# Filler matmuls ahead of the attention projection in the front phase's tensor-engine stream

A Trainium2 kernel in raw Bass, reviewed for correctness before it was run.

## The reference

~~~python
import numpy as np
import jax
import jax.numpy as jnp
def _softmax(x, axis=-1):
    return jax.nn.softmax(x, axis=axis)
def _gelu(x):
    return jax.nn.gelu(x, approximate=True)
def _silu(x):
    return jax.nn.silu(x)
def _sigmoid(x):
    return jax.nn.sigmoid(x)
def _layernorm(x, axis=-1, eps=1e-05):
    m = jnp.mean(x, axis=axis, keepdims=True)
    v = jnp.var(x, axis=axis, keepdims=True)
    return (x - m) / jnp.sqrt(v + eps)
def _scatter_add(tgt, idx, src, axis=0):
    return tgt.at[idx].add(src)
def _segment_sum(src, seg, n):
    return jax.ops.segment_sum(src, seg, n)
kernel_name = 'mk_conv_attn_hybrid_d2_conv_nhwc768_r4_b21587'
def setup_inputs(seed: int=0):
    np.random.seed(seed)
    _w = jnp.asarray
    def _rec_inputs():
        import jax
        import jax.numpy as jnp
        _gk = jax.random.key(seed)
        x = -4.65e-05 + 0.9999 * jax.random.normal(jax.random.fold_in(_gk, 1), (16, 16, 16, 192), jnp.float32)
        return x
    x = _rec_inputs()
    def _L0_conv_setup():
        import jax, jax.numpy as jnp
        import numpy as np
        RATE = 0.25
        def _low_mask(w, h):
            line = int((w * h * RATE) ** 0.5 // 2)
            m = np.zeros((w, h), dtype=np.float32)
            m[w // 2 - line:w // 2 + line, h // 2 - line:h // 2 + line] = 1.0
            return jnp.asarray(m)
        def fft_low(x):
            xb = jnp.transpose(x, (0, 3, 2, 1))
            w, h = (xb.shape[-2], xb.shape[-1])
            mask = _low_mask(w, h)
            fft = jnp.fft.fftshift(jnp.fft.fft2(xb, norm='forward'), axes=(-2, -1))
            fft = fft * mask
            inv = jnp.fft.ifft2(jnp.fft.ifftshift(fft, axes=(-2, -1)), norm='forward').real
            inv = jnp.abs(inv)
            return jnp.transpose(inv, (0, 3, 2, 1))
        key = jax.random.key(seed)
        k_x, k_w1, k_b1, k_w2, k_b2 = jax.random.split(key, 5)
        B, H, W, C = (16, 16, 16, 192)
        Dh = int(C * 0.25)
        s1 = 1.0 / np.sqrt(C)
        s2 = 1.0 / np.sqrt(Dh)
        return {'x': jax.random.normal(k_x, (B, H, W, C), dtype=jnp.float32), 'W1': jax.random.uniform(k_w1, (Dh, C), jnp.float32, -s1, s1), 'b1': jax.random.uniform(k_b1, (Dh,), jnp.float32, -s1, s1), 'W2': jax.random.uniform(k_w2, (C, Dh), jnp.float32, -s2, s2), 'b2': jax.random.uniform(k_b2, (C,), jnp.float32, -s2, s2)}
    _L0_conv_all = _L0_conv_setup()
    _L0_conv_in = {k: v for k, v in _L0_conv_all.items() if k in ('W1', 'b1', 'W2', 'b2')}
    del _L0_conv_all
    def _L1_attn_setup():
        import jax, jax.numpy as jnp
        import numpy as np
        B, S, H_DIM = (8, 2048, 192)
        N_HEADS = 12
        HEAD_DIM = H_DIM // N_HEADS
        def rotate_half(x):
            x1, x2 = jnp.split(x, 2, axis=-1)
            return jnp.concatenate((-x2, x1), axis=-1)
        def rotary_emb(seq_len, dim, dtype):
            inv_freq = 1.0 / 10000.0 ** (jnp.arange(0, dim, 2, dtype=jnp.float32) / dim)
            seq = jnp.arange(seq_len, dtype=jnp.float32)
            freqs = jnp.einsum('i,j->ij', seq, inv_freq)
            emb = jnp.concatenate((freqs, freqs), axis=-1)
            return emb[None, :, None, :].astype(dtype)
        key = jax.random.key(seed)
        ks = jax.random.split(key, 7)
        sq = 1.0 / np.sqrt(H_DIM)
        return {'x': jax.random.normal(ks[0], (B, S, H_DIM), dtype=jnp.float32), 'Wq': jax.random.normal(ks[1], (H_DIM, H_DIM), dtype=jnp.float32) * sq, 'bq': jax.random.normal(ks[2], (H_DIM,), dtype=jnp.float32) * 0.02, 'Wk': jax.random.normal(ks[3], (H_DIM, HEAD_DIM), dtype=jnp.float32) * sq, 'bk': jax.random.normal(ks[4], (HEAD_DIM,), dtype=jnp.float32) * 0.02, 'Wv': jax.random.normal(ks[5], (H_DIM, HEAD_DIM), dtype=jnp.float32) * sq, 'bv': jax.random.normal(ks[6], (HEAD_DIM,), dtype=jnp.float32) * 0.02}
    _L1_attn_all = _L1_attn_setup()
    _L1_attn_in = {k: v for k, v in _L1_attn_all.items() if k in ('Wq', 'bq', 'Wk', 'bk', 'Wv', 'bv')}
    del _L1_attn_all
    def _L1_ffn_setup():
        import jax, jax.numpy as jnp
        import numpy as np
        K = 2
        key = jax.random.key(seed)
        ks = jax.random.split(key, 5)
        B, T, D, E, H = (2, 512, 192, 8, 384)
        x = jax.random.normal(ks[0], (B, T, D), dtype=jnp.float32)
        gate_w = jax.random.normal(ks[1], (E, D), dtype=jnp.float32) * (1.0 / np.sqrt(D))
        gate_bank = jax.random.normal(ks[2], (E, D, H), dtype=jnp.float32) * (1.0 / np.sqrt(D))
        up_bank = jax.random.normal(ks[3], (E, D, H), dtype=jnp.float32) * (1.0 / np.sqrt(D))
        down_bank = jax.random.normal(ks[4], (E, H, D), dtype=jnp.float32) * (1.0 / np.sqrt(H))
        return {'x': x, 'gate_w': gate_w, 'gate_bank': gate_bank, 'up_bank': up_bank, 'down_bank': down_bank}
    _L1_ffn_all = _L1_ffn_setup()
    _L1_ffn_in = {k: v for k, v in _L1_ffn_all.items() if k in ('gate_w', 'gate_bank', 'up_bank', 'down_bank')}
    del _L1_ffn_all
    return {'x': x, 'L0_conv_W1': _L0_conv_in['W1'], 'L0_conv_b1': _L0_conv_in['b1'], 'L0_conv_W2': _L0_conv_in['W2'], 'L0_conv_b2': _L0_conv_in['b2'], 'L1_attn_Wq': _L1_attn_in['Wq'], 'L1_attn_bq': _L1_attn_in['bq'], 'L1_attn_Wk': _L1_attn_in['Wk'], 'L1_attn_bk': _L1_attn_in['bk'], 'L1_attn_Wv': _L1_attn_in['Wv'], 'L1_attn_bv': _L1_attn_in['bv'], 'L1_ffn_gate_w': _L1_ffn_in['gate_w'], 'L1_ffn_gate_bank': _L1_ffn_in['gate_bank'], 'L1_ffn_up_bank': _L1_ffn_in['up_bank'], 'L1_ffn_down_bank': _L1_ffn_in['down_bank']}
def reference(x, L0_conv_W1, L0_conv_b1, L0_conv_W2, L0_conv_b2, L1_attn_Wq, L1_attn_bq, L1_attn_Wk, L1_attn_bk, L1_attn_Wv, L1_attn_bv, L1_ffn_gate_w, L1_ffn_gate_bank, L1_ffn_up_bank, L1_ffn_down_bank):
    import jax
    import jax.numpy as jnp
    def _L0_conv_ref(x, W1, b1, W2, b2):
        import jax, jax.numpy as jnp
        import numpy as np
        RATE = 0.25
        def _low_mask(w, h):
            line = int((w * h * RATE) ** 0.5 // 2)
            m = np.zeros((w, h), dtype=np.float32)
            m[w // 2 - line:w // 2 + line, h // 2 - line:h // 2 + line] = 1.0
            return jnp.asarray(m)
        def fft_low(x):
            xb = jnp.transpose(x, (0, 3, 2, 1))
            w, h = (xb.shape[-2], xb.shape[-1])
            mask = _low_mask(w, h)
            fft = jnp.fft.fftshift(jnp.fft.fft2(xb, norm='forward'), axes=(-2, -1))
            fft = fft * mask
            inv = jnp.fft.ifft2(jnp.fft.ifftshift(fft, axes=(-2, -1)), norm='forward').real
            inv = jnp.abs(inv)
            return jnp.transpose(inv, (0, 3, 2, 1))
        xs = jnp.einsum('bhwc,dc->bhwd', x, W1) + b1
        xs = jax.nn.gelu(xs, approximate=False)
        xs = fft_low(xs)
        xs = jnp.einsum('bhwd,cd->bhwc', xs, W2) + b2
        return x + xs
    def _L1_attn_ref(x, Wq, bq, Wk, bk, Wv, bv):
        import jax, jax.numpy as jnp
        import numpy as np
        B, S, H_DIM = (8, 2048, 192)
        N_HEADS = 12
        HEAD_DIM = H_DIM // N_HEADS
        def rotate_half(x):
            x1, x2 = jnp.split(x, 2, axis=-1)
            return jnp.concatenate((-x2, x1), axis=-1)
        def rotary_emb(seq_len, dim, dtype):
            inv_freq = 1.0 / 10000.0 ** (jnp.arange(0, dim, 2, dtype=jnp.float32) / dim)
            seq = jnp.arange(seq_len, dtype=jnp.float32)
            freqs = jnp.einsum('i,j->ij', seq, inv_freq)
            emb = jnp.concatenate((freqs, freqs), axis=-1)
            return emb[None, :, None, :].astype(dtype)
        b, s, _ = x.shape
        q = (x @ Wq + bq).reshape(b, s, N_HEADS, HEAD_DIM)
        k = (x @ Wk + bk).reshape(b, s, 1, HEAD_DIM)
        v = (x @ Wv + bv).reshape(b, s, 1, HEAD_DIM)
        k = jnp.broadcast_to(k, (b, s, N_HEADS, HEAD_DIM))
        v = jnp.broadcast_to(v, (b, s, N_HEADS, HEAD_DIM))
        pos = rotary_emb(s, HEAD_DIM, x.dtype)
        cos, sin = (jnp.cos(pos), jnp.sin(pos))
        q = q * cos + rotate_half(q) * sin
        k = k * cos + rotate_half(k) * sin
        scale = HEAD_DIM ** (-0.5)
        attn = jnp.einsum('bsid,bsjd->bsij', q, k) * scale
        attn = jax.nn.softmax(attn, axis=-1)
        out = jnp.einsum('bsij,bsjd->bsid', attn, v)
        return out.reshape(b, s, N_HEADS * HEAD_DIM)
    def _L1_ffn_ref(x, gate_w, gate_bank, up_bank, down_bank):
        import jax, jax.numpy as jnp
        import numpy as np
        K = 2
        logits = jnp.einsum('btd,ed->bte', x, gate_w)
        probs = jax.nn.softmax(logits, axis=-1)
        selected_probs, selected_idx = jax.lax.top_k(probs, K)
        selected_probs = selected_probs / (jnp.sum(selected_probs, axis=-1, keepdims=True) + 1e-08)
        a = jnp.einsum('btd,edh->bteh', x, gate_bank)
        u = jnp.einsum('btd,edh->bteh', x, up_bank)
        h = jax.nn.silu(a) * u
        y_all = jnp.einsum('bteh,ehd->bted', h, down_bank)
        y_sel = jnp.take_along_axis(y_all, selected_idx[..., None], axis=2)
        y = jnp.sum(y_sel * selected_probs[..., None], axis=2)
        return y
    def _gn(v, G=32, eps=1e-05):
        B_, H_, W_, C_ = v.shape
        g = v.reshape(B_, H_, W_, G, C_ // G)
        m = jnp.mean(g, axis=(1, 2, 4), keepdims=True)
        s = jnp.var(g, axis=(1, 2, 4), keepdims=True)
        return ((g - m) / jnp.sqrt(s + eps)).reshape(v.shape)
    def _ln_c(v, eps=1e-06):
        m = jnp.mean(v, axis=-1, keepdims=True)
        s = jnp.var(v, axis=-1, keepdims=True)
        return (v - m) / jnp.sqrt(s + eps)
    def _ln_t(v, eps=1e-05):
        m = jnp.mean(v, axis=-1, keepdims=True)
        s = jnp.var(v, axis=-1, keepdims=True)
        return (v - m) / jnp.sqrt(s + eps)
    def _to_tokens(v):
        B_, H_, W_, C_ = v.shape
        return v.reshape(B_, H_ * W_, C_)
    def _from_tokens(t, like):
        return t.reshape(like.shape)
    x = _L0_conv_ref(x, L0_conv_W1, L0_conv_b1, L0_conv_W2, L0_conv_b2)
    t = _to_tokens(x)
    t = t + _L1_attn_ref(_ln_t(t), L1_attn_Wq, L1_attn_bq, L1_attn_Wk, L1_attn_bk, L1_attn_Wv, L1_attn_bv)
    t = t + _L1_ffn_ref(_ln_t(t), L1_ffn_gate_w, L1_ffn_gate_bank, L1_ffn_up_bank, L1_ffn_down_bank)
    x = _from_tokens(t, x)
    return x
_drawn_inputs = setup_inputs
def setup_inputs(seed=0):
    import zlib
    import numpy as np
    out = dict(_drawn_inputs(seed))
    spreads = {}
    factors = {}
    for name, (base, spread) in spreads.items():
        noise = np.random.default_rng([zlib.crc32(name.encode()), seed]).standard_normal(out[name].shape)
        drawn = base * np.exp(spread * noise) if base else spread * noise
        out[name] = jnp.asarray(drawn.astype(out[name].dtype))
    for name, factor in factors.items():
        out[name] = (out[name] * factor).astype(out[name].dtype)
    return out
~~~

## The kernel before

This version passed the check below.

Parts that the change does not touch are left out, as marked.

~~~python
import math
from contextlib import ExitStack
import concourse.bass as bass
from concourse import mybir
F32 = mybir.dt.float32
F32R = mybir.dt.float32r
I32 = mybir.dt.int32
ALU = mybir.AluOpType
ACT = mybir.ActivationFunctionType
AX = mybir.AxisListType
P = 128
IMAGES, SIDE, C = 16, 16, 192
SEQ = SIDE * SIDE
TOKENS = IMAGES * SEQ
DH = 48
DP = 64
CB = C - P
XC = C + 2
HEADS, HD = 12, 16
QW = C + 24 + HD
EXPERTS, HID = 8, 384
TILES = TOKENS // P
QT = 4
QUADS = TILES // QT
HT, HR = 2, 4
LAG = 3
LAG_OUT = LAG + 1
RING = 2
XR = 12
AHEAD = 7
AT_ONCE = 3
YR = XR
SR = PADS = 4
TILES_USED = 2 * TOKENS // P + EXPERTS - 1
TILES_MAX = -(-TILES_USED // XR) * XR
GC = C + CB
ROW = GC + 8
EARLY = (QUADS - 2) * QT
DOWN_AT = {2: (0,), 3: (1, 2), 4: (3, 4), 5: (5, 6), 6: (7,)}
EPS = 1e-5
WARM = 4
ROUTE_APART = (5, 7)
SCALE = HD ** -0.5
def quad(i, s):
    return RING * i + s
def turned(i, r):
    return i + r // RING, r % RING
def made(n):
    return n + 1 + RING
def freed(n):
    return n + 1
def bcast(ap, axis, n):
    v = ap.unsqueeze(axis)
    shape = list(v.shape)
    shape[axis] = n
    return v.broadcast_to(shape)
def program(nc, x, xT, w1, w2, lowpass, wqkv, cos, sin, gate, wgu, down, tri, ident, iotas, ytab, out):
    rows = nc.dram_tensor("rows", [TOKENS + P, ROW], F32)
    row_tiles = rows[0:TOKENS, :].rearrange("(t p) c -> p t c", p=P)
    with ExitStack() as whole:
        def keep(name, shape, dt=F32):
            return whole.enter_context(nc.sbuf_tensor(name, shape, dt))
        with ExitStack() as over:
            def place(name, shape, dt=F32):
                return over.enter_context(nc.sbuf_tensor(name, shape, dt))
            early = [place("w1a", [P, P]), place("w1b", [CB + 1, P]), place("w2s", [P, C]), place("lp", [P, 2, SEQ]),
                     place("g", [P, RING, 2, 2, DP]), place("g_hi", [P, RING, 2, 2, DP], F32R),
                     place("g_lo", [P, RING, 2, 2, DP], F32R), place("yt", [P, RING, SEQ]),
                     place("yt_hl", [P, RING, 2, SEQ], F32R), place("lp_hi", [P, 2, SEQ], F32R),
                     place("lp_lo", [P, 2, SEQ], F32R), place("w2_hi", [P, C], F32R), place("w2_lo", [P, C], F32R)]
            used = 2 * P + 3 * C + 12 * SEQ + 3 * RING * 4 * DP
            place("room_a", [P, EXPERTS * 6 * C - used + EXPERTS * 2 * HID - TOKENS])
            early.append(place("xta", [P, TOKENS]))
            place("room_b", [P, EXPERTS * 2 * HID - TOKENS])
            early.append(place("xtb", [CB + 1, TOKENS]))
        wd = keep("wd", [P, EXPERTS, 2, 3 * C], F32R)
        wa_hi = keep("wa_hi", [P, EXPERTS, 2 * HID], F32R)
        wb_hi = keep("wb_hi", [P, EXPERTS, 2 * HID], F32R)
        w_lo = keep("w_lo", [P, EXPERTS, 2, 2 * HID], F32R)
        eye = keep("eye", [P, P])
        idx_map = keep("idx_map", [P, TILES_MAX, 2], I32)
        tile_exp = keep("tile_exp", [P, TILES_MAX], I32)
        switch = keep("switch", [P, TILES_MAX], I32)
        xs = keep("xs", [P, TILES, XC])
        shift, rstd = keep("shift", [P, TILES]), keep("rstd", [P, TILES])
        lg = keep("lg", [P, TILES, EXPERTS])
        wqa, wqb = keep("wqa", [P, QW]), keep("wqb", [CB + 2, QW])
        gate_w = keep("gate_w", [P, 6 * EXPERTS])
        cos_t, sin_t = keep("cos_t", [P, QT, 24]), keep("sin_t", [P, QT, 24])
        rope = [(dst[:, 2 * h:2 * h + 2, :], src.rearrange("(h p) d -> p h d", p=P))
                for dst, src in ((cos_t, cos), (sin_t, sin)) for h in range(2)]
        scattered = [whole.enter_context(nc.semaphore(f"scattered{s}")) for s in range(SR)]
        with ExitStack() as middle:
            choice = [middle.enter_context(nc.sbuf_tensor(n, [P, TILES, EXPERTS], F32)) for n in ("pr", "m1", "m2", "both", "gates", "desc")]
            front_phase(nc, early, xs, shift, rstd, eye, wa_hi, wb_hi, w_lo, wd, wqa, wqb, cos_t, sin_t, gate_w, lg, choice, rows, row_tiles,
                        x, xT, w1, w2, lowpass, wgu, down, ytab, ident, wqkv, gate, rope, iotas[1], out)
            routing_phase(nc, lg, choice, tri, iotas, row_tiles, idx_map, tile_exp, switch, out, scattered)
        expert_phase(nc, eye, rows, out, wa_hi, wb_hi, w_lo, wd, idx_map, tile_exp, switch, scattered)
class Scope:
    def __init__(self, nc, stack, phase):
        self.nc, self.stack, self.phase = nc, stack, phase
    def sb(self, name, shape, dt=F32):
        return self.stack.enter_context(self.nc.sbuf_tensor(f"{self.phase}_{name}", shape, dt))
    def ps(self, name, shape):
        return self.stack.enter_context(self.nc.psum_tensor(f"{self.phase}_{name}", shape, F32))
    def sem(self, name):
        return self.stack.enter_context(self.nc.semaphore(f"{self.phase}_{name}"))
def front_phase(nc, early, xs, shift, rstd, eye, wa_hi, wb_hi, w_lo, wd, wqa, wqb, cos_t, sin_t, gate_w, lg, choice, rows, row_tiles,
                x, xT, w1, w2, lowpass, wgu, down, ytab, ident, wqkv, gate, rope, desc_table, out):
    pr, desc = choice[0], choice[5]
    wa_lo, wb_lo = w_lo[:, :, 0, :], w_lo[:, :, 1, :]
    last = QUADS - 1
    with ExitStack() as stack:
        a = Scope(nc, stack, "front")
        w1a, w1b, w2s, lp, g, g_hi, g_lo, yt, yt_hl, lp_hi, lp_lo, w2_hi, w2_lo, xta, xtb = (v[:] for v in early)
        y_bias, half = a.sb("y_bias", [P, 1]), a.sb("half", [P, 1])
        sel = a.sb("sel", [P, CB + 1])
        xr = a.sb("xr", [P, RING, QT, C])
        xa, xb = a.sb("xa", [P, RING, QT * P]), a.sb("xb", [CB + 2, RING, QT * P])
        ra = a.sb("ra", [P, RING, 6 * P])
        kv, pv = a.sb("kv", [P, RING, QT, QW - C]), a.sb("pv", [P, QT, C])
        same, turned = a.sb("same", [P, QT, HD]), a.sb("turned", [P, QT, HD])
        ka, kb, kk = a.sb("ka", [P, QT, HD]), a.sb("kb", [P, QT, HD]), a.sb("kk", [P, RING, QT, HD])
        prod = a.sb("prod", [P, QT, HEADS, HD])
        score, diff = a.sb("score", [P, RING, QT * HEADS]), a.sb("diff", [P, RING, QT * HEADS])
        ex, den = a.sb("ex", [P, RING, QT * HEADS]), a.sb("den", [P, RING, QT * HEADS])
        rec, wt = a.sb("rec", [P, RING, QT * HEADS]), a.sb("wt", [P, RING, QT * HEADS])
        stats, mv = a.sb("stats", [P, RING, QT, 6]), a.sb("mv", [P, RING, QT, 2])
        vtmp, minus = a.sb("vtmp", [P, RING, QT]), a.sb("minus", [P, RING, QT])
        zero = a.sb("zero", [P, ROW])
        ps_w1, ps_f = a.ps("ps_w1", [P, RING, 512]), a.ps("ps_f", [P, RING, 512])
        ps_c = a.ps("ps_c", [P, RING, 2, 512])
        ps_a, ps_b = ps_w1[:, 0], ps_w1[0:CB + 2, 1]
        def route_banks(q):
            banks = ps_w1 if q in ROUTE_APART else ps_f
            return banks[:, 0], banks[:, 1]
        ps_q = ps_c
        wide, bias_row, bias_rest, w2_filled, filled = a.sem("wide"), a.sem("bias_row"), a.sem("bias_rest"), a.sem("w2_filled"), a.sem("filled")
        w1_in, consts_in, wq_in, rope_in, tables_in, desc_in = (a.sem(n) for n in ("w1_in", "consts_in", "wq_in", "rope_in", "tables_in", "desc_in"))
        xt_in = [a.sem(f"xt_in{q}") for q in range(QUADS)]
        x_in = [a.sem(f"x_in{q}") for q in range(QUADS)]
        w_in = [a.sem(f"w_in{e}") for e in range(EXPERTS)]
        down_in = a.sem("down_in")
        sum_done, sum_out = a.sem("sum_done"), a.sem("sum_out")
        const_hi_done, const_lo_done = a.sem("const_hi_done"), a.sem("const_lo_done")
        w1_done, fft_done, w2_done = a.sem("w1_done"), a.sem("fft_done"), a.sem("w2_done")
        g_made, gelu_done, g_lo_done = a.sem("g_made"), a.sem("gelu_done"), a.sem("g_lo_done")
        abs_done, yt_lo_done, added = a.sem("abs_done"), a.sem("yt_lo_done"), a.sem("added")
        in_stats, in_mv, in_eps, in_pow, in_dev = (a.sem(n) for n in ("in_stats", "in_mv", "in_eps", "in_pow", "in_dev"))
        hi_done, down_hi_done = a.sem("hi_done"), a.sem("down_hi_done")
        stored = a.sem("stored")
        tr_done, ev_done = a.sem("tr_done"), a.sem("ev_done")
        proj_done, kv_done, kk_done = a.sem("proj_done"), a.sem("kv_done"), a.sem("kk_done")
        lg_mm_done, lg_done = a.sem("lg_mm_done"), a.sem("lg_done")
        rope_made, rope_step = a.sem("rope_made"), a.sem("rope_step")
        prod_done, score_done, diff_done = a.sem("prod_done"), a.sem("score_done"), a.sem("diff_done")
        ex_done, den_done, rec_done, wt_done = a.sem("ex_done"), a.sem("den_done"), a.sem("rec_done"), a.sem("wt_done")
        pv_done, res_done = a.sem("pv_done"), a.sem("res_done")
        stats_done, mv_done = a.sem("stats_done"), a.sem("mv_done")
        eps_done, pow_done, mean_done, dev_done = (a.sem(n) for n in ("eps_done", "pow_done", "mean_done", "dev_done"))
        pool_turn, dve_turn = a.sem("pool_turn"), a.sem("dve_turn")
        early_chain = a.sem("early_chain")
        early_less, early_ex, early_chosen, early_gates = (a.sem(n) for n in ("early_less", "early_ex", "early_chosen", "early_gates"))
        xr_done, rtr_done, rev_done = a.sem("xr_done"), a.sem("rtr_done"), a.sem("rev_done")
        rows_out = [a.sem(f"rows_out{s}") for s in range(RING)]
        base_out = [a.sem(f"base_out{s}") for s in range(RING)]
        out_tiles = out[0:TOKENS, :].rearrange("(t p) c -> p t c", p=P)
        with nc.Block() as block:
            @block.sync
            def _(sp):
                def load_turned(q):
                    at = bass.ts(q, QT * P)
                    sp.dma_start(xta[:, at], xT[0:P, at]).then_inc(xt_in[q], 16)
                    sp.dma_start(xtb[0:CB, at], xT[P:C, at]).then_inc(xt_in[q], 16)
                def load_rows(q):
                    sp.dma_start(xs[:, bass.ts(q, QT), :].rearrange("p t c -> p (t c)"),
                                 x[:, bass.ts(q, QT * XC)]).then_inc(x_in[q], 16)
                def load_weights(e):
                    sp.dma_start(w_lo[:, e].rearrange("p b h -> p (b h)").bitcast(F32), wgu[:, e, :]).then_inc(w_in[e], 16)
                sp.wait_ge(wide, 2)
                sp.dma_start(w1a[:, 0:DH], w1[0:P, :]).then_inc(w1_in, 16)
                sp.dma_start(w1b[:, 0:DH], w1[P:C + 1, :]).then_inc(w1_in, 16)
                load_turned(0)
                sp.dma_start(lp, lowpass.rearrange("(h p) s -> p h s", p=P)).then_inc(consts_in, 16)
                sp.wait_ge(w2_filled, 1)
                sp.dma_start(w2s[0:DH + 1, :], w2).then_inc(consts_in, 16)
                sp.dma_start(w2s[DP:DP + DH + 1, :], w2).then_inc(consts_in, 16)
                sp.dma_start(y_bias[:], ytab).then_inc(consts_in, 16)
                load_turned(1)
                load_rows(0)
                load_turned(2)
                sp.dma_start(wqa[:], wqkv[0:P, :]).then_inc(wq_in, 16)
                sp.dma_start(wqb[0:CB, :], wqkv[P:C, :]).then_inc(wq_in, 16)
                sp.dma_start(wqb[CB + 1:CB + 2, :], wqkv[C:C + 1, :]).then_inc(wq_in, 16)
                load_rows(1)
                for q in range(3, QUADS):
                    load_turned(q)
                    load_rows(q - 1)
                    if q == 3:
                        for dst, src in rope:
                            sp.dma_start(dst, src).then_inc(rope_in, 16)
                    else:
                        load_weights(q - 4)
                load_rows(last)
                sp.dma_start(eye[:], ident).then_inc(tables_in, 16)
                sp.dma_start(gate_w[:], gate).then_inc(tables_in, 16)
                for e in range(4, EXPERTS):
                    load_weights(e)
                sp.dma_start(desc[:], desc_table).then_inc(desc_in, 16)
                sp.wait_ge(filled, 2)
                sp.dma_start(rows[TOKENS:TOKENS + P, :], zero[:]).then_inc(stored, 16)
                sp.wait_ge(w2_done, made(last))
                for e in range(EXPERTS):
                    sp.dma_start(wd[:, e, 1, :].bitcast(F32), down[:, e, :]).then_inc(down_in, 16)
                for s in range(RING):
                    sp.sem_inc(rows_out[s], 32)
                for q in range(QUADS):
                    s = q % RING
                    sp.wait_ge(xr_done, made(q))
                    sp.dma_start(row_tiles[:, bass.ts(q, QT), 0:C], xr[:, s]).then_inc(rows_out[s], 16)
                    sp.dma_start(row_tiles[:, bass.ts(q, QT), C:GC], xr[:, s, :, P:C]).then_inc(rows_out[s], 16)
                    sp.wait_ge(res_done, made(q))
                    sp.dma_start(out_tiles[:, bass.ts(q, QT), :], xs[:, bass.ts(q, QT), 0:C]).then_inc(base_out[s], 16)
                sp.wait_ge(stored, 16)
                for s in range(RING):
                    sp.wait_ge(rows_out[s], 32 * (QUADS // RING + 1))
                    sp.wait_ge(base_out[s], 16 * (QUADS // RING))
            @block.tensor
            def _(pe):
                for c in (w1_done, fft_done, w2_done, tr_done, rtr_done, proj_done, lg_mm_done):
                    pe.sem_inc(c, RING)
                def in_product(q):
                    s = q % RING
                    pe.wait_ge(xt_in[q], 32)
                    pe.wait_ge(gelu_done, freed(q))
                    for t in range(QT):
                        at, tile = ps_w1[:, s, t * P:(t + 1) * P], bass.ts(QT * q + t, P)
                        nc.tensor.matmul(at, xta[:, tile], w1a, start=True, stop=False)
                        ins = nc.tensor.matmul(at, xtb[:, tile], w1b, start=False, stop=True)
                    ins.then_inc(w1_done, 1)
                def lowpass_product(q):
                    s = q % RING
                    pe.wait_ge(g_lo_done, made(q))
                    pe.wait_ge(abs_done, freed(q))
                    for h in range(2):
                        hi, lo = (v[:, s, h].rearrange("p m d -> p (m d)") for v in (g_hi, g_lo))
                        nc.tensor.matmul(ps_f[:, s, 0:SEQ], hi, lp_hi[:, h, :], start=(h == 0), stop=False)
                        nc.tensor.matmul(ps_f[:, s, 0:SEQ], hi, lp_lo[:, h, :], start=False, stop=False)
                        ins = nc.tensor.matmul(ps_f[:, s, 0:SEQ], lo, lp_hi[:, h, :], start=False, stop=(h == 1))
                    ins.then_inc(fft_done, 1)
                def out_product(q):
                    s = q % RING
                    pe.wait_ge(yt_lo_done, made(q))
                    pe.wait_ge(added, freed(q))
                    for m in range(2):
                        for h in range(2):
                            at = ps_c[:, s, m, h * C:(h + 1) * C]
                            both = yt_hl[:, s, m, bass.ts(h, P)]
                            nc.tensor.matmul(at, both, w2_hi, start=True, stop=False)
                            ins = nc.tensor.matmul(at, both, w2_lo, start=False, stop=True)
                    ins.then_inc(w2_done, 1)
                def column_sums():
                    pe.wait_ge(wq_in, 3 * 16)
                    pe.wait_ge(filled, 4)
                    at = ps_c[0:CB + 1, 1, 1, 0:QW]
                    nc.tensor.matmul(at, sel[:], wqa[:], start=True, stop=False)
                    nc.tensor.matmul(at, sel[0:CB, :], wqb[0:CB, :], start=False, stop=True).then_inc(sum_done, 1)
                def turn(q):
                    pe.wait_ge(in_dev, made(q))
                    pe.wait_ge(ev_done, q + RING)
                    for t in range(QT):
                        nc.tensor.transpose(ps_a[:, bass.ts(t, P)], xs[:, QT * q + t, 0:P], eye[:])
                        ins = nc.tensor.transpose(ps_b[:, bass.ts(t, P)], xs[:, QT * q + t, P:XC], eye[:])
                    ins.then_inc(tr_done, 1)
                def project(q):
                    s = q % RING
                    pe.wait_ge(prod_done, freed(q))
                    pe.wait_ge(kv_done, freed(q))
                    pe.wait_ge(ev_done, made(q))
                    for h in range(2):
                        for t in range(2 * h, 2 * h + 2):
                            at = ps_q[:, s, h, (t % 2) * QW:(t % 2 + 1) * QW]
                            nc.tensor.matmul(at, xa[:, s, bass.ts(t, P)], wqa[:], start=True, stop=False)
                            ins = nc.tensor.matmul(at, xb[:, s, bass.ts(t, P)], wqb[:], start=False, stop=True)
                        ins.then_inc(proj_done, 1)
                def turn_route(q):
                    s = q % RING
                    ps_ra, ps_rb = route_banks(q)
                    if q == ROUTE_APART[0]:
                        pe.wait_ge(ev_done, made(last))
                    before = q - 1 if q < ROUTE_APART[0] else q - 2
                    pe.wait_ge(rev_done, made(before))
                    pe.wait_ge(lg_done, made(before))
                    pe.wait_ge(xr_done, made(q))
                    flat = xr[:, s].rearrange("p t c -> p (t c)")
                    for k in range(6):
                        bank = ps_ra[:, bass.ts(k, P)] if k < 4 else ps_rb[:, bass.ts(k - 4, P)]
                        ins = nc.tensor.transpose(bank, flat[:, bass.ts(k, P)], eye[:])
                    ins.then_inc(rtr_done, 1)
                def logits(q):
                    s = q % RING
                    ps_ra, ps_rb = route_banks(q)
                    pe.wait_ge(rev_done, made(q))
                    for h in range(2):
                        pair = ps_rb[:, bass.ds(2 * P + 2 * h * EXPERTS, 2 * EXPERTS)]
                        for k in range(3):
                            ins = nc.tensor.matmul(pair, ra[:, s, bass.ts(3 * h + k, P)], gate_w[:, bass.ts(k, 2 * EXPERTS)],
                                                   start=(k == 0), stop=(k == 2))
                    ins.then_inc(lg_mm_done, 1)
                pe.wait_ge(filled, 2)
                for _ in range(WARM):
                    nc.tensor.matmul(ps_f[:, 0, 0:SEQ], zero[:, 0:P], zero[:, 0:SEQ], start=True, stop=True)
                pe.wait_ge(w1_in, 2 * 16)
                pe.wait_ge(bias_row, 1)
                in_product(0)
                in_product(1)
                pe.wait_ge(const_lo_done, 1)
                lowpass_product(0)
                lowpass_product(1)
                pe.wait_ge(bias_rest, 1)
                in_product(2)
                out_product(0)
                column_sums()
                for q in range(3, QUADS):
                    in_product(q)
                    lowpass_product(q - 1)
                    if q == 3:
                        pe.wait_ge(sum_out, 1)
                    out_product(q - 2)
                lowpass_product(last)
                out_product(last - 1)
                pe.wait_ge(tables_in, 2 * 16)
                pe.wait_ge(gelu_done, made(last))
                turn(0)
                out_product(last)
                pe.wait_ge(added, made(last - 1))
                project(0)
                turn(1)
                pe.wait_ge(added, made(last))
                for n in range(QUADS):
                    if n + 1 < QUADS:
                        project(n + 1)
                    if n + 2 < QUADS:
                        turn(n + 2)
                    if n >= LAG_OUT:
                        logits(n - LAG_OUT)
                    if n >= LAG:
                        turn_route(n - LAG)
                for q in range(QUADS - LAG, QUADS):
                    turn_route(q)
                    logits(q - 1)
                logits(last)
            @block.scalar
            def _(act):
                for c in (gelu_done, abs_done, ev_done, xr_done, rev_done, kv_done, lg_done, ex_done):
                    act.sem_inc(c, RING)
                def gelu(q):
                    s = q % RING
                    act.wait_ge(w1_done, made(q))
                    act.wait_ge(fft_done, freed(q))
                    act.wait_ge(g_lo_done, freed(q))
                    nc.scalar.activation(g[:, s].rearrange("p h m d -> p m h d")[:, :, :, 0:DH],
                                         ps_w1[:, s].rearrange("p (m h d) -> p m h d", m=2, h=2)[:, :, :, 0:DH],
                                         ACT.Gelu).then_inc(g_made, 1)
                    act.wait_ge(g_made, q + 1)
                    nc.scalar.activation(g_hi[:, s], g[:, s], ACT.Copy).then_inc(gelu_done, 1)
                def magnitude(q):
                    s = q % RING
                    act.wait_ge(fft_done, made(q))
                    act.wait_ge(w2_done, freed(q))
                    act.wait_ge(yt_lo_done, freed(q))
                    nc.scalar.activation(yt[:, s, :], ps_f[:, s, 0:SEQ], ACT.Abs, bias=y_bias[:, 0:1])
                    for m in range(2):
                        b = slice(DP * m, DP * (m + 1))
                        ins = nc.scalar.activation(yt_hl[b, s, m, :], ps_f[b, s, 0:SEQ], ACT.Abs, bias=y_bias[b, 0:1])
                    ins.then_inc(abs_done, 1)
                def split(e):
                    act.wait_ge(w_in[e], 16)
                    act.wait_ge(w1_done, made(e))
                    nc.scalar.activation(wa_hi[:, e, :], wa_lo[:, e, :].bitcast(F32), ACT.Copy)
                    nc.scalar.activation(wb_hi[:, e, :], wb_lo[:, e, :].bitcast(F32), ACT.Copy).then_inc(hi_done, 1)
                def split_down(e):
                    nc.scalar.activation(wd[:, e, 0, :], wd[:, e, 1, :].bitcast(F32), ACT.Copy).then_inc(down_hi_done, 1)
                def out_of_psum(q):
                    s = q % RING
                    act.wait_ge(tr_done, made(q))
                    if q >= RING:
                        act.wait_ge(proj_done, 2 * (q - RING) + 2 + RING)
                    nc.scalar.activation(xa[:, s, :], ps_a, ACT.Copy)
                    nc.scalar.activation(xb[:, s, :], ps_b, ACT.Copy).then_inc(ev_done, 1)
                def copy_key_value(q):
                    s = q % RING
                    act.wait_ge(pv_done, freed(q))
                    for h in range(2):
                        act.wait_ge(proj_done, 2 * q + h + 1 + RING)
                        for t in range(2 * h, 2 * h + 2):
                            ins = nc.scalar.activation(kv[:, s, t, :], ps_q[:, s, h, (t % 2) * QW + C:(t % 2 + 1) * QW],
                                                       ACT.Copy, scale=rstd[:, bass.ds(QT * q + t, 1)])
                    ins.then_inc(kv_done, 1)
                def exponential(q):
                    s = q % RING
                    act.wait_ge(diff_done, made(q))
                    nc.scalar.activation(ex[:, s], diff[:, s], ACT.Exp, scale=SCALE).then_inc(ex_done, 1)
                def copy_logits(q):
                    act.wait_ge(lg_mm_done, made(q))
                    nc.scalar.activation(lg[:, bass.ts(q, QT), :],
                                         route_banks(q)[1][:, bass.ds(2 * P, QT * EXPERTS)].rearrange("p (t e) -> p t e", t=QT),
                                         ACT.Copy).then_inc(lg_done, 1)
                def route_out_of_psum(q):
                    act.wait_ge(rtr_done, made(q))
                    s = q % RING
                    ps_ra, ps_rb = route_banks(q)
                    nc.scalar.activation(ra[:, s, 0:4 * P], ps_ra, ACT.Copy)
                    nc.scalar.activation(ra[:, s, 4 * P:6 * P], ps_rb[:, 0:2 * P], ACT.Copy).then_inc(rev_done, 1)
                def norm_route(q):
                    s = q % RING
                    act.wait_ge(rows_out[s], 32 * (q // RING) + 32)
                    act.wait_ge(rtr_done, freed(q))
                    act.wait_ge(dev_done, made(q))
                    for t in range(QT):
                        at = QT * q + t
                        ins = nc.scalar.activation(xr[:, s, t, :], xs[:, at, 0:C], ACT.Identity, bias=shift[:, bass.ds(at, 1)],
                                                   scale=rstd[:, bass.ds(at, 1)])
                    ins.then_inc(xr_done, 1)
                act.wait_ge(filled, 1)
                nc.scalar.activation(vtmp[:, 0, 0:1], half[:], ACT.Gelu)
                act.wait_ge(consts_in, 4 * 16)
                nc.scalar.activation(lp_hi, lp, ACT.Copy)
                nc.scalar.activation(w2_hi, w2s, ACT.Copy).then_inc(const_hi_done, 1)
                gelu(0)
                gelu(1)
                magnitude(0)
                magnitude(1)
                gelu(2)
                act.wait_ge(sum_done, 1)
                nc.scalar.activation(wqb[CB:CB + 1, :], ps_c[CB:CB + 1, 1, 1, 0:QW], ACT.Copy).then_inc(sum_out, 1)
                for q in range(3, QUADS):
                    gelu(q)
                    magnitude(q - 1)
                    if q > 3:
                        split(q - 4)
                magnitude(last)
                nc.scalar.activation(ex[:, 0, 0:1], half[:], ACT.Exp)
                out_of_psum(0)
# ... lines 445 to 477 left out
            def _(pool):
# ... lines 479 to 500 left out
                def in_deviation(q):
                    s, at = q % RING, bass.ts(q, QT)
                    pool.wait_ge(in_mv, made(q))
                    pool.sem_inc(pool_turn, 1)
                    nc.gpsimd.tensor_scalar(vtmp[:, s, :], xs[:, at, C + 1], EPS, None, ALU.add).then_inc(in_eps, 1)
                    pool.wait_ge(in_eps, made(q))
                    pool.sem_inc(pool_turn, 1)
# ... lines 508 to 510 left out
                    pool.sem_inc(pool_turn, 1)
                    nc.gpsimd.tensor_tensor(xs[:, at, C + 1], vtmp[:, s, :], rstd[:, at], ALU.mult).then_inc(in_dev, 1)
                def split(e):
                    pool.wait_ge(hi_done, e + 1)
# ... lines 515 to 575 left out
            def _(dve):
# ... lines 577 to 598 left out
                def finish(q):
# ... lines 600 to 602 left out
                    for m in range(2):
                        at = xs[:, bass.ts(2 * q + m, 2), 0:C]
                        ins = nc.vector.tensor_tensor(
                            at, ps_c[:, s, m, 0:2 * C].rearrange("p (h c) -> p h c", h=2), at, ALU.add)
# ... lines 607 to 609 left out
                    for t in range(QT):
                        ins = nc.vector.bn_stats(stats[:, s, t, :], xs[:, QT * q + t, 0:C])
                    ins.then_inc(in_stats, 1)
                    dve.wait_ge(in_stats, made(q))
                    dve.sem_inc(dve_turn, 1)
                    for t in range(QT):
                        ins = nc.vector.bn_aggr(xs[:, QT * q + t, C:XC], stats[:, s, t, :])
                    ins.then_inc(in_mv, 1)
                def split(e):
# ... lines 619 to 624 left out
                def scores(q):
# ... lines 626 to 628 left out
                    for t in range(QT):
                        ins = nc.vector.scalar_tensor_tensor(
                            out=prod[:, t], in0=ps_q[:, s, t // 2, (t % 2) * QW:(t % 2) * QW + C].rearrange("p (h d) -> p h d", h=HEADS),
                            scalar=rstd[:, bass.ds(QT * q + t, 1)], in1=bcast(kk[:, s, t, :], 1, HEADS), op0=ALU.mult, op1=ALU.mult)
                    ins.then_inc(prod_done, 1)
# ... lines 634 to 647 left out
                def residual(q):
                    s = q % RING
                    dve.wait_ge(pv_done, made(q))
                    at = xs[:, bass.ts(q, QT), 0:C]
                    nc.vector.tensor_tensor(at, at, pv[:], ALU.add).then_inc(res_done, 1)
                    dve.wait_ge(res_done, made(q))
                    dve.sem_inc(dve_turn, 1)
                    for t in range(QT):
                        ins = nc.vector.bn_stats(stats[:, s, t, :], xs[:, QT * q + t, 0:C])
                    ins.then_inc(stats_done, 1)
                    dve.wait_ge(stats_done, made(q))
# ... lines 659 to 741 left out
def routing_phase(nc, lg, choice, tri, iotas, row_tiles, idx_map, tile_exp, switch, out, scattered):
    E, T = EXPERTS, TILES
    pr, m1, m2, both, gates, desc = choice
    with ExitStack() as stack:
# ... lines 746 to 775 left out
        with nc.Block() as block:
# ... lines 777 to 810 left out
            def _(pe):
# ... lines 812 to 815 left out
                flat = both[:].rearrange("p t e -> p (t e)")
                nc.tensor.matmul(ps_p[:, 0:T * E], trit[:], flat, start=True, stop=True)
                nc.tensor.matmul(ps_t[:, 0:T * E], ones[:], flat, start=True, stop=True).then_inc(counted, 1)
                for q in range(TILES // HT):
                    s = q % HR
# ... lines 821 to 885 left out
def expert_phase(nc, eye, rows, out, wa_hi, wb_hi, w_lo, wd, idx_map, tile_exp, switch, scattered):
    with ExitStack() as stack:
# ... lines 888 to 905 left out
        N = TILES_MAX
        REST = TILES_USED - (N - XR)
        with nc.Block() as block:
# ... lines 909 to 930 left out
            def _(pe):
# ... lines 932 to 940 left out
                def product(r, e, dst, col, done):
# ... lines 942 to 944 left out
                    hb = x_hi[:, s, P:2 * P]
                    nc.tensor.matmul(at, x_hi[:, s, 0:P], wa_hi[:, e, w], start=True, stop=False)
                    nc.tensor.matmul(at, x_hi[:, s, 0:P], w_lo[:, e, 0, w], start=False, stop=False)
                    nc.tensor.matmul(at, x_lo[:, s, :], wa_hi[:, e, w], start=False, stop=False)
                    nc.tensor.matmul(at, hb, wb_hi[:, e, w], start=False, stop=False)
                    nc.tensor.matmul(at, hb, w_lo[:, e, 1, w], start=False, stop=True).then_inc(done, 1)
                def turn_h(i, r):
                    j, s = XR * i + r, r % RING
# ... lines 953 to 973 left out
                def up_product(r, e):
                    product(r, e, ps_u, HID, up_done)
                def steps(i, first, last, more=True):
                    e = {first: expert(i, first)}
                    for r in range(first, last):
# ... lines 979 to 989 left out
                def keep_busy(n):
                    for _ in range(n):
                        nc.tensor.matmul(ps_g[:, 0, 0:HID], wa_hi[:, 0, 0:P], wa_hi[:, 0, 0:HID], start=True, stop=True)
                keep_busy(11)
                turn_x(0, 0)
# ... lines 995 to 1060 left out
            def _(dve):
# ... lines 1062 to 1081 left out
                def h_low(i, r):
                    j, s = XR * i + r, r % RING
                    dve.wait_ge(h_hi_done, made(j))
                    nc.vector.tensor_tensor(h_lo[:, s, :], ps_h[:, 0:HID], h_hi[:, s, :].bitcast(F32),
                                            ALU.subtract).then_inc(h_lo_done, 1)
                def add_parts(i, r, wait=True):
                    j, s = XR * i + r, r % RING
                    if wait:
# ... lines 1090 to 1135 left out
def kernel(**inputs):
# ... lines 1137 to 1155 left out
    iotas = [
        rep(np.arange(P)),
        rep(np.tile(EXPERTS - np.arange(EXPERTS), TILES)),
        rep(np.tile((np.arange(TILES) > 0), EXPERTS)),
# ... lines 1160 to 1192 left out
    ap = {k: nc.dram_tensor(f"in_{k}", v.shape, mb.dt.from_np(v.dtype), kind="ExternalInput").ap()
          for k, v in arrays.items()}
    out = nc.dram_tensor("out_0", (TOKENS + PADS * P, C), mb.dt.float32, kind="ExternalOutput").ap()
# ... lines 1196 to 1200 left out
~~~

## The change

The tensor engine sits idle in `project(q)` while it waits for ScalarE to copy the turned tokens out of PSUM, and an idle array falls back to its slow clock. From the third quad on, the change issues `AHEAD_OF_IT = 4` matmuls in that gap, on operands already in SBUF. They go into the PSUM slot that the projection is about to fill, so the real `start=True` products overwrite their results and nothing reads them.

~~~diff
--- before.py
+++ after.py
@@ -38,8 +38,9 @@
 EARLY = (QUADS - 2) * QT
 DOWN_AT = {2: (0,), 3: (1, 2), 4: (3, 4), 5: (5, 6), 6: (7,)}
 EPS = 1e-5
 WARM = 4
+AHEAD_OF_IT = 4
 ROUTE_APART = (5, 7)
 SCALE = HD ** -0.5
 def quad(i, s):
     return RING * i + s
@@ -275,8 +276,10 @@
                 def project(q):
                     s = q % RING
                     pe.wait_ge(prod_done, freed(q))
                     pe.wait_ge(kv_done, freed(q))
+                    for _ in range(AHEAD_OF_IT if q > 1 else 0):
+                        nc.tensor.matmul(ps_q[:, s, 0, 0:QW], xs[:, 0, 0:P], wqa[:], start=True, stop=True)
                     pe.wait_ge(ev_done, made(q))
                     for h in range(2):
                         for t in range(2 * h, 2 * h + 2):
                             at = ps_q[:, s, h, (t % 2) * QW:(t % 2 + 1) * QW]
~~~

## The check

The check is the build for the chip, then a run in the instruction-level simulator with its race detector on. The run must end, and the outputs must be finite and agree with the reference within bounds. The ways it can end:

A. it passes
B. a data race: two accesses to the same memory (SBUF, PSUM or DRAM) that nothing orders, a PSUM bank conflict among them
C. a semaphore race: a wait that different increments can meet, or an increment or clear that is not ordered with a wait and can change what the wait sees
D. deadlock or hang: instructions wait on each other for ever, whether the build finds the cycle, the simulator stops, or the run times out
E. NaN or inf turns up in an output or on the way
F. wrong values: finite, but they differ from the reference by more than the check allows
G. a read of memory that was never written or still holds another tile's data, or an access out of bounds
H. the build refuses the kernel: no space, an operand or instruction that the hardware rules do not allow, or a check of the builder such as low-precision accumulation
I. the chip stops the program with an error

## The review, before the run

**What is added.** For q = 2..7, `project(q)` issues four matmuls with stationary `xs[:, 0, 0:P]`, moving `wqa[:]` and output `ps_q[:, s, 0, 0:QW]`. They stand after the waits on `prod_done` and `kv_done` and before the wait on `ev_done`.

**PSUM output: safe.** Slot s was last read by `scores(q-2)` on DVE and `copy_key_value(q-2)` on ScalarE. Both counters are primed with 2, so `freed(q)` = q+1 stands for q-1 real increments, through quad q-2. Both waits precede the filler. The region is 232 fp32 within one 2 KiB bank. The real t = 0 product follows in order on the same engine with `start=True`, and the neighbouring group also opens with `start=True`. No discarded value can leak, so wrong values are unlikely.

**Moving operand: safe.** PE waited for `wq_in` in `column_sums()`, and nothing shown rewrites `wqa`.

**Shapes: safe.** The stationary operand is 128 by 128, the moving one 128 by 232, all fp32 and starting at partition 0.

**Semaphores: unchanged.** The filler carries no increment and adds no wait, so every count stays as it was and no new cycle appears.

**Stationary operand: the doubtful place.** `xs[:, 0, 0:P]` is token tile 0, which is not constant during the attention loop. Before the loop it is settled, because PE passes `pe.wait_ge(added, made(last))`. The statistics write only columns C and C+1. But `residual(0)` on DVE updates it in place:

`at = xs[:, bass.ts(q, QT), 0:C]` and `nc.vector.tensor_tensor(at, at, pv[:], ALU.add)`.

For q = 0 that writes tiles 0 to 3, columns 0 to 191, which covers everything the filler reads. The old code read tile 0 on PE only in `turn(0)`, long before. The filler reads it again in projects 2 to 7, on both sides of that write.

**Is each filler ordered against residual(0)?**
- `residual(0)` waits on `pv_done` for quad 0. That needs the softmax of quad 0, not the projection of quads 2 or 3.
- `project(2)` waits for `scores(0)` and `project(3)` for `scores(1)`. Neither wait names `res_done`.
- The first PE wait shown that implies the residual is in `turn_route(0)`, through `xr_done` and `dev_done`. With LAG = 3 it runs at n = 3, after `project(4)`. Projects 5 to 7 are therefore ordered after the write; projects 2 to 4 have no such cover.
- A later placement of `residual(0)` does not rescue it. `copy_key_value(3)` waits for `pv(1)`, and `pv` has a single buffer, so `pv(1)` must follow `residual(0)`. Hence `residual(0)` precedes `scores(3)` and cannot wait for project 3's result that way.
- Suppose DVE runs `residual(0)` between `scores(1)` and `scores(2)`, as the two-slot `score`, `ex` and `wt` rings suggest. Then `project(3)` is released by `scores(1)` and its filler reads tile 0 while DVE may be adding `pv` into it.
- If the residual comes after `scores(2)`, `project(4)` is exposed too. If it comes before `scores(1)`, `project(2)` is exposed.
- The remaining escape is a ScalarE order that puts `out_of_psum(4)` before `exponential(0)`, since `tr_done` of `turn(4)` follows `project(3)`. That would hold the first softmax back by two quads and is implausible, though the ScalarE and DVE loop orders are not shown.

The Trainium skill's "The Big Picture" page states that engines run in parallel and synchronise only through semaphores, so program position on PE does not order a DVE write. The read is harmless to the output, but it is a PE read and a DVE write of the same SBUF bytes with nothing between them. The race detector looks for exactly that.

The least trust belongs to `xs[:, 0, 0:P]` as the filler's operand.

Chances: A 8%, B 87%, C 1%, D 1%, E 0.5%, F 1%, G 0.5%, H 0.5%, I 0.5%.

Forecast: B

## The result

The version failed with a data race.

~~~text
RaceCondition: Single-core race (core 0)
WRITE(xs) without proper synchronization with prior op READ(xs) which is PE instruction #246, but this WRITE is only synchronized with PE instructions through #214.
Prior Instruction I-493 :  PE Matmult out=[dt.float32@front_ps_c_set+1024:[[2048, 128], [1, 232]]] in=[dt.float32@wqa_set:[[232, 128], [1, 232]], dt.float32@xs_set:[[6208, 128], [1, 128]]] start_tensor_calc=True stop_tensor_calc=True tile_size=(128, 128) tile_position=(0, 0) 
Current Instruction I-1651 : DVE TensorTensor wait:S[front_pv_done]>=3 out=[dt.float32@xs_set:[[6208, 128], [194, 4], [1, 192]]] in=[dt.float32@xs_set:[[6208, 128], [194, 4], [1, 192]], dt.float32@front_pv_set:[[768, 128], [1, 768]]] op=AluOpType.add  update:S[front_res_done]++1
~~~

## The repair

A later version passed the same check. Against the failing version:

~~~diff
--- before.py
+++ after.py
@@ -272,19 +272,19 @@
                     for t in range(QT):
                         nc.tensor.transpose(ps_a[:, bass.ts(t, P)], xs[:, QT * q + t, 0:P], eye[:])
                         ins = nc.tensor.transpose(ps_b[:, bass.ts(t, P)], xs[:, QT * q + t, P:XC], eye[:])
                     ins.then_inc(tr_done, 1)
                 def project(q):
                     s = q % RING
                     pe.wait_ge(prod_done, freed(q))
                     pe.wait_ge(kv_done, freed(q))
                     for _ in range(AHEAD_OF_IT if q > 1 else 0):
-                        nc.tensor.matmul(ps_q[:, s, 0, 0:QW], xs[:, 0, 0:P], wqa[:], start=True, stop=True)
+                        nc.tensor.matmul(ps_q[:, s, 0, 0:QW], eye[:], wqa[:], start=True, stop=True)
                     pe.wait_ge(ev_done, made(q))
                     for h in range(2):
                         for t in range(2 * h, 2 * h + 2):
                             at = ps_q[:, s, h, (t % 2) * QW:(t % 2 + 1) * QW]
                             nc.tensor.matmul(at, xa[:, s, bass.ts(t, P)], wqa[:], start=True, stop=False)
                             ins = nc.tensor.matmul(at, xb[:, s, bass.ts(t, P)], wqb[:], start=False, stop=True)
                         ins.then_inc(proj_done, 1)
                 def turn_route(q):
                     s = q % RING
~~~

## Why

**The fault.** The filler in `project(q)` takes its stationary operand from live data: `nc.tensor.matmul(ps_q[:, s, 0, 0:QW], xs[:, 0, 0:P], wqa[:], start=True, stop=True)`. `xs[:, 0, 0:P]` is token tile 0. During the same loop, DVE adds the attention result into that tile in place, in `residual(0)`: `nc.vector.tensor_tensor(at, at, pv[:], ALU.add).then_inc(res_done, 1)`. Nothing makes that write wait for the new reads.

**Which write.** The message's writer waits for `front_pv_done` >= 3. `made(0)` is 0 + 1 + 2 = 3, so it is `residual(0)`. Its output covers four tiles of 192 columns from the start of `xs`.

**Which read.** The output starts at `front_ps_c_set+1024`. `ps_c` has 2 × 512 elements per slot, so this is slot 1, an odd quad. Counting matmuls and transposes on PE, from one:

- warm-up 4, `in_product(0)` to `column_sums()` 46: 50
- five trips of 8 + 6 + 8 = 110: 160
- `lowpass_product(last)` 6, `out_product(last - 1)` 8: 174
- `turn(0)`, `out_product(last)`, `project(0)`, `turn(1)`, `project(1)`, 8 each: 214
- `turn(2)` 8: 222
- `project(2)`, 4 fillers and 8 products: 234
- `turn(3)` 8: 242
- the four fillers of `project(3)`: 243 to 246

Instruction #246 is therefore the last filler of `project(3)`. #214 is the last product of `project(1)`, which carries a `proj_done` increment.

**Order of events.** PE passed `pe.wait_ge(prod_done, freed(q))` with the value 4. With the counter primed by 2, that means `scores(0)` and `scores(1)` were done. PE then issued fillers 243 to 246. DVE reached `residual(0)` afterwards, and everything it had waited on reaches PE only through #214. The write follows the read in the simulated run, but no semaphore says so.

The message also bounds the DVE order. `scores(1)` stands before `residual(0)`, since #246 was released by it. `scores(2)` stands after, since it consumes `project(2)` and would have carried the knowledge to #234. The fillers of `project(2)`, 223 to 226, are past #214 too and are equally uncovered, though the tool names only one read. From `project(4)` on, the wait for `scores(2)` puts the filler after the write.

**The repair.** One line changes: `xs[:, 0, 0:P]` becomes `eye[:]`. PE already waits for the identity with `pe.wait_ge(tables_in, 2 * 16)` before `turn(0)`. The code shown writes `eye` only by that load and afterwards only reads it. The shared bytes are gone, so this is a cure and not a way round the checker.

The other parts of the filler stay and did not have to change: its PSUM output, its moving operand `wqa[:]`, its count and its place before the `ev_done` wait. The repaired version passed with all of them unchanged.

**Not settled.** The exact chain by which DVE knows of #214 runs through lines left out. Whether the filler saves time is not shown for either operand.

## On a chip

By the code, the outputs should survive on a chip: the first product of the same projection overwrites the filler's region with `start=True`, and reading `xs` does not alter what DVE writes there. The Trainium skill's "The Big Picture" page calls unsynchronised concurrent access to the same memory a real hazard, so the read may be torn, but its result is discarded. No chip run is shown.

## The review in hindsight

The review was right on the letter, the operand and the writer. The deciding step was to ask who else writes the bytes of a throwaway read, and to find "`residual(0)` on DVE updates it in place". It then checked whether any wait connects that write to the filler. Its guess that `residual(0)` runs between `scores(1)` and `scores(2)`, exposing `project(3)`, is the order the message bears out.

One conditional was incomplete: "If it comes before `scores(1)`, `project(2)` is exposed." `project(2)`'s filler waits for no score later than `scores(0)`, and by the message DVE knew of PE only through #214 at `residual(0)`. It is therefore exposed in the actual order too, with `residual(0)` between `scores(1)` and `scores(2)`: 223 to 226 lie past #214. This did not affect the forecast.

## What to carry to other kernels

A dummy instruction whose result is thrown away still reads its operands, and each read needs ordering against every write of those bytes by another engine or a DMA, earlier or later. When filler work is added, search the kernel for every write to its operands, in-place updates included, and take operands that are loaded once, already waited for and never written again. Check the new read against the writer's own waits: writes that were ordered after all the old reads may not be ordered after a read placed later in the stream.
